# A change to a kernel

A Trainium2 kernel in raw Bass. Each change is traced through the code before it is run; then its result is given, and at the end why.

## The inputs

From the reference program:

~~~python
kernel_name = 'mk_hybrid_d2_jaxref_r8_12bae8'
~~~

The reference program's inputs, by name, type and shape:

~~~text
L0_attn_a_x: float32 [2, 512, 512]
L0_attn_a_w_q: float32 [512, 512]
L0_attn_a_w_k: float32 [512, 512]
L0_attn_a_w_v: float32 [512, 512]
L0_attn_a_w_o: float32 [512, 512]
L0_attn_b_W_in: float32 [2048, 512]
L0_attn_b_conv_w: float32 [1024, 4]
L0_attn_b_conv_b: float32 [1024]
L0_attn_b_W_x: float32 [64, 1024]
L0_attn_b_W_dt: float32 [1024, 32]
L0_attn_b_b_dt: float32 [1024]
L0_attn_b_A_log: float32 [1024, 16]
L0_attn_b_D: float32 [1024]
L0_attn_b_W_out: float32 [512, 1024]
L0_ffn_w_gate: float32 [1376, 512]
L0_ffn_b_gate: float32 [1376]
L0_ffn_w_up: float32 [1376, 512]
L0_ffn_b_up: float32 [1376]
L0_ffn_w_down: float32 [512, 1376]
L0_ffn_b_down: float32 [512]
L1_attn_a_wq: float32 [4096, 512]
L1_attn_a_wk: float32 [1024, 512]
L1_attn_a_wv: float32 [1024, 512]
L1_attn_a_wo: float32 [512, 4096]
L1_attn_b_w_gate: float32 [1376, 512]
L1_attn_b_w_up: float32 [1376, 512]
L1_attn_b_w_down: float32 [512, 1376]
L1_ffn_route_w: float32 [8, 512]
L1_ffn_A: float32 [8, 16, 512]
L1_ffn_Bw: float32 [8, 512, 16]
~~~

## The kernel

This version passes the check below. Parts that the changes do not touch are left out, as marked.

~~~python
from contextlib import ExitStack
import numpy as np
import concourse.bass as bass
from concourse import mybir
F32 = mybir.dt.float32
F32R = mybir.dt.float32r
I32 = mybir.dt.int32
BF16 = mybir.dt.bfloat16
ALU = mybir.AluOpType
ACT = mybir.ActivationFunctionType
AX = mybir.AxisListType
P = 128
B, L, H = 2, 512, 512
TT, HC = L // P, H // P
INTER = 1376
# ... lines 16 to 25 left out
A_VW = 32
BITS = 5
ARENA = 19300
TOPK = INTER // 2
TK_W = [512, 512, INTER - 1024]
LN_EPS, RMS_EPS = 1e-5, 1e-6
RING, RING_IN = 8, 4
HL = L // 2
QS = 8
def unit_names():
    names = [("aq", m) for m in range(HC)] + [("ak", m) for m in range(HC)]
    names += [("av", c) for c in range(HC)] + [("ao", c) for c in range(HC)]
    names += [(w, k) for k in range(FK) for w in ("fg", "fu", "fd")]
    names += [(w, i) for i in range(DT) for w in ("mx", "mg", "mo")]
    names += [("gv", i) for i in range(2 * HC)] + [("gk", g) for g in range(G_KV)]
    names += [(w, h) for h in range(G_KV * G_REP) for w in ("gq", "go")]
    names += [(w, j, c) for j in range(len(TK_W)) for w in ("tg", "tu") for c in range(HC)]
    names += [("td", k) for k in range(FK)]
    return names
UNIT_AT = {n: i for i, n in enumerate(unit_names())}
def schedule():
    s = []
    def ffn(b):
        s = []
        for k in range(FK + 1):
            s += [("fproj", b, k), ("fmul", b, k)] if k < FK else []
            s += [("fdown", b, k - 1)] if k else []
        return s
    def scan(b):
# ... lines 55 to 62 stand in the diff
            out.append(item)
            want = (n + 1) * len(c) // len(a)
            out += c[done:want]
            done = want
        return out
# ... lines 68 to 76 stand in the diff
    both = [("ln", 0), ("ln", 1)], [("lora", 0), ("lora", 1)]
    s += both[0] + both[1] + both[0] + [("topk", 0), ("topk", 1)] + both[0] + both[1]
    return s
def item_units(item):
    kind = item[0]
    if kind == "attn_qkv":
        return [("aq", m) for m in range(HC)] + [("ak", m) for m in range(HC)] + [("av", c) for c in range(HC)]
    if kind == "attn_out":
        return [("ao", c) for c in range(HC)]
    if kind == "fproj":
        return [("fg", item[2]), ("fu", item[2])]
    if kind == "fdown":
        return [("fd", item[2])]
    if kind == "mproj":
        return [("mx", i) for i in range(DT)]
    if kind == "mback":
        i = item[2]
        return ([("mg", i)] if i < DT else []) + ([("mo", i - 1)] if i else [])
    if kind == "gqa":
        out = [("gv", i) for i in range(2 * HC)] + [("gk", 0), ("gq", 0), ("gq", 1)]
        for h in range(GH):
            if h + 2 < GH:
                out.append(("gq", h + 2))
            if (h + 2) % G_REP == 0 and h + 2 < GH:
                out.append(("gk", (h + 2) // G_REP))
            if h % G_REP == 0 and h:
                out += [("go", h - G_REP + r) for r in range(G_REP)]
        return out + [("go", GH - G_REP + r) for r in range(G_REP)]
    if kind == "topk":
        return [(w, j, c) for j in range(len(TK_W)) for w in ("tg", "tu") for c in range(HC)] + [("td", k) for k in range(FK)]
    return []
def attention_banks():
    banks, n = {}, 0
    for g in range(-A_LEAD, A_HEADS):
        for r in range(TT):
            if g + A_LEAD < A_HEADS:
                banks[g + A_LEAD, r] = n % 2
                n += 1
            if r == 1 and turns_maxima(g):
                banks["maxima", (g + 1) // 2] = n % 2
                n += 1
    return banks
def turns_maxima(g):
    return g % 2 == 1 and 0 <= (g + 1) // 2 < A_HEADS // 2
def columns(widths):
    at, out = 0, {}
    for name, w in widths:
        out[name] = (at, at + w)
        at += w
    return out, at
CONST, CONST_W = columns([("ident", P), ("mask", P), ("key_scale", P), ("cos", L), ("sin", L), ("rev", E)])
SMALL, SMALL_W = columns([("b_gate", FK), ("b_up", FK), ("conv_w", DT * K_CONV), ("conv_b", DT), ("b_dt", DT), ("D", DT),
                          ("A_log", DT * N_ST), ("W_x", DT * 64), ("W_dt", D_IN), ("route_A", HC * (E * R_LORA + E)), ("Bw", H)])
SEMS = """const_in small_in bdown_in x_in x_out unit_in_0 unit_in_1 unit_in_2 unit_in_3
unit_hi unit_split unit_used consts_ready eps_set negA_exp dve_step act_step x_added
ln_stat ln_sqrt ln_rows ln_turned ln_hi ln_lo
a_proj a_hi a_lo a_stack_out_0 a_stack_out_1 a_stack_in_0 a_stack_in_1 a_stack_in_2 a_v a_v_kept a_ones
a_scores a_max a_max_split a_max_turned a_max_rows a_max_in_0 a_max_in_1 a_scores_T a_exp a_values a_quad_kept a_quad_turned a_normed o_turned o_hi o_lo a_out
f_gate f_up f_gated f_mul f_split f_acc
m_proj m_pad_zero m_pad m_conv m_silu m_ssm m_ssm_kept m_rms_in m_rms_sqrt m_rows m_turned m_rows_kept m_bc_out m_bc_in_0 m_bc_in_1
m_dt_pre m_dt_exp m_dt_ln m_dt_clip m_dt_sub m_dtx m_dA m_u m_h m_hc m_y m_y_kept
# ... lines 138 to 144 stand in the diff
    total, done = 0, {}
    for it in items:
        n = per.get(it[0], 0)
        if it[0] == "fdown" and it[2] == FK - 1 or it[0] == "mback" and it[2] == DT:
            n = TT
        total += n
        done[it[1]] = total if n else done.get(it[1], 0)
    return done
def hybrid_layers(nc, x_d, units_d, const_d, small_d, bdown_d, out_d):
    items = schedule()
    order = [u for it in items for u in item_units(it)]
    down_units = [u for u, name in enumerate(order) if name[0] in ("fd", "mo", "td")]
    row_done = added_by_row(items)
    first_unit, n = [], 0
    for it in items:
        first_unit.append(n)
        n += len(item_units(it))
    with ExitStack() as ctx:
        def sb(name, shape, dt=F32):
            return ctx.enter_context(nc.sbuf_tensor(name, shape, dt))
        s = {n: ctx.enter_context(nc.semaphore(n)) for n in SEMS}
        unit_in = [s["unit_in_0"], s["unit_in_1"], s["unit_in_2"], s["unit_in_3"]]
        stack_in = [s["a_stack_in_0"], s["a_stack_in_1"], s["a_stack_in_2"]]
        bc_in = [s["m_bc_in_0"], s["m_bc_in_1"]]
        max_in = [s["a_max_in_0"], s["a_max_in_1"]]
        stack_out = [s["a_stack_out_0"], s["a_stack_out_1"]]
        const = sb("const_sb", [P, CONST_W])
# ... lines 172 to 179 left out
        x = sb("x_sb", [P, B, TT, H])
        hT_hi = sb("hT_hi", [P, B, HC, L], F32R)
        hT_lo = sb("hT_lo", [P, B, HC, L], F32R)
# ... lines 183 to 190 left out
        f_hi = sb("f_hi", [P, 2, 512], F32R)
        f_lo = sb("f_lo", [P, 2, 512], F32R)
# ... lines 193 to 232 left out
        g_k_hi, g_k_lo = f_hi, f_lo
# ... lines 234 to 243 left out
        k_s, k_u, k_abs = cut("k", TT * INTER, TT), cut("k", TT * INTER, TT), cut("k", TT * INTER, TT)
        k_eq = cut("k", INTER)
        k_junk = cut("k", INTER, 2, BF16)
        k_sign = k_eq[:, :].bitcast(BF16)
        k_sum, k_low, k_high = cut("k", 2), cut("k", 1, 1, I32), cut("k", 1, 1, I32)
        k_cnt, k_drop = cut("k", TT), cut("k", TT)
        k_t, k_cand, k_ok = cut("k", TT, 1, I32), cut("k", TT, 1, I32), cut("k", TT, 1, I32)
# ... lines 251 to 256 left out
        ps = ctx.enter_context(nc.psum_tensor("ps", [P, 8, 512], F32))
# ... lines 258 to 266 left out
        def counting(eng, step=None):
            made, seen, uses = {}, {}, {}
            def did(ins, sem=None):
                sem = step if sem is None else sem
                ins.then_inc(sem, 1)
                made[sem.name] = made.get(sem.name, 0) + 1
                eng.wait_ge(sem, made[sem.name])
            def go(ins, sem=None):
                sem = step if sem is None else sem
                ins.then_inc(sem, 1)
                made[sem.name] = made.get(sem.name, 0) + 1
            def own(sem, back):
                if made.get(sem.name, 0) > back:
                    eng.wait_ge(sem, made[sem.name] - back)
            def need(sem, k=1):
                seen[sem.name] = seen.get(sem.name, 0) + k
                eng.wait_ge(sem, seen[sem.name])
# ... lines 284 to 293 left out
            return dict(did=did, go=go, own=own, need=need, reuse=reuse, f_reuse=f_reuse, skip_f=skip_f)
        block = ctx.enter_context(nc.Block())
        @block.sync
        def _(sp):
# ... lines 298 to 315 left out
            for n, it in enumerate(items):
                nxt = first_unit[n] + len(item_units(it))
                b = it[1]
                if it[0] == "attn_qkv":
                    load_units(first_unit[n] + 2 * HC)
# ... lines 321 to 323 left out
                                c["need"](sem)
# ... lines 325 to 329 left out
                elif it[0] == "attn_heads":
# ... lines 331 to 348 left out
                elif it[0] == "mturn":
# ... lines 350 to 354 left out
                elif it[0] == "scan" and it[2:] in ((0, DT - 1, 1), (1, 0, 0)):
                    load_units(first_unit[n] + RING_IN)
                    left = it[4] * QS // 2
                    sp.wait_ge(s["m_u"], (2 * b + 1) * DT * N_ST // 2 - left)
                    sp.wait_ge(s["m_hc"], (2 * b + 1) * DT * N_ST // 2 - left)
                    load_bc(b, 1, 1 - it[4])
# ... lines 361 to 363 left out
            for b in range(B):
                sp.wait_ge(s["x_added"], row_done[b])
                sp.dma_start(out_d[b].rearrange("(t p) h -> p t h", p=P), x[:, b]).then_inc(s["x_out"], 16)
            sp.wait_ge(s["x_out"], 16 * B)
        @block.gpsimd
        def _(pool):
            c = counting(pool)
            need = c["need"]
            at, ropes = {"u": 0}, {"all": 0, "q": 0}
            pool.wait_ge(s["const_in"], 16)
            def split_units(upto):
                while at["u"] < min(upto, len(order)):
                    u = at["u"]
                    raw, r = w_in[:, u % RING_IN], u % RING
                    pool.wait_ge(unit_in[u % RING_IN], 16 * (u // RING_IN + 1))
                    if u >= RING:
                        pool.wait_ge(s["unit_used"], u - RING + 1)
                    c["did"](nc.gpsimd.tensor_scalar(w_hi[:, r], raw, 1.0, 1.0, ALU.mult, ALU.mult), s["unit_hi"])
                    c["did"](nc.gpsimd.tensor_tensor(w_lo[:, r], raw, w_hi[:, r].bitcast(F32), ALU.subtract), s["unit_split"])
                    at["u"] += 1
            for n, it in enumerate(items):
                if it[0] == "scan":
                    _, b, half, i, q = it
                    split_units(min(first_unit[n] + RING - 1, first_unit[n] + 4))
                    if q == 0 and i % 2 == 0:
                        c["need"](s["m_dtx"])
                    if i == 0:
                        pool.wait_ge(bc_in[q], 16 * 4 * (2 * b + half + 1))
                    for st in range(q * QS, (q + 1) * QS, 2):
                        c["reuse"]("m_u", s["m_h"], 2, 2)
# ... lines 394 to 399 stand in the diff
                        if name[0] not in ("gk", "gq"):
                            continue
                        split_units(first_unit[n] + min(k + RING - 1, len(names)))
                        need(s["g_swap"], 2)
                        sw = g_sw[:, ropes["all"] % 2]
                        c["did"](nc.gpsimd.tensor_tensor(sw, sw, col("sin"), ALU.mult), s["g_rot"])
                        ropes["all"] += 1
                        if name[0] == "gq":
                            need(s["g_q_high"])
                            r = ropes["q"] % 2
                            c["did"](nc.gpsimd.tensor_tensor(g_q_lo[:, r], g_qk[:, r], g_q_hi[:, r].bitcast(F32), ALU.subtract), s["g_q_split"])
                            ropes["q"] += 1
                    split_units(first_unit[n] + len(names))
                else:
                    split_units(first_unit[n] + len(item_units(it)))
        @block.tensor
        def _(pe):
            c = counting(pe)
            need = c["need"]
            T = nc.tensor
            drains, drained = {}, {}
            at = {"u": 0, "owed": 0, "stacks": [0, 0, 0], "maxima": [0, 0]}
            def claim(bank, sem):
                if bank in drained:
                    pe.wait_ge(*drained[bank])
                drains[sem.name] = drains.get(sem.name, 0) + 1
                drained[bank] = (sem, drains[sem.name])
                return ps[:, bank]
            def mm(out, lhsT, rhs, start, stop, sem=None):
# ... lines 429 to 431 left out
                elif at["owed"]:
# ... lines 433 to 450 left out
            def project(bank_ap, name, b, sem):
                hi, lo = unit(name)
                for k in range(HC):
                    w = slice(k * P, (k + 1) * P)
                    mm3(bank_ap, hi[:, w], lo[:, w], hT_hi[:, b, k], hT_lo[:, b, k], k == 0, k == HC - 1,
# ... lines 456 to 468 left out
            def ln(b):
                need(s["ln_rows"], TT)
                turn_tiles(xn, s["ln_turned"], s["ln_lo"])
                need(s["ln_lo"], HC)
            def attn_qkv(b):
# ... lines 474 to 476 left out
                for t in range(TT):
                    rows(claim(t, s["a_v_kept"]), [("av", k) for k in range(HC)], hT_hi[:, b], hT_lo[:, b], t, H, s["a_v"])
                release(HC)
                need(s["a_v_kept"], TT)
            def attn_heads(b):
                if b == 0:
                    need(s["a_ones"], 2 * TT + 1)
                for g in range(-A_LEAD, A_HEADS + 2):
                    for r in range(TT):
# ... lines 486 to 497 left out
                        if 0 <= g < A_HEADS:
# ... lines 499 to 501 left out
                            bank = 2 + r // 2 * 2
                            if r % 2 == 0:
                                if bank + 1 in drained:
                                    pe.wait_ge(*drained[bank + 1])
                                claim(bank, s["a_exp"])
                                drained[bank + 1] = drained[bank]
                            mm(ps[:, bank + r % 2], a_k[0:66, g % 6, w], a_q[0:66, g % 6], True, True, s["a_scores_T"] if r % 2 else None)
                        if 0 < g <= A_HEADS:
                            head = g - 1
                            bank, rows_at = 6 + head // 4 % 2, head % 4 * A_VW
                            if r % 2 == 0:
                                need(s["a_exp"])
                            if (head % 4, r) == (0, 0):
                                claim(bank, s["a_quad_kept"])
                            ins = T.matmul(ps[rows_at:rows_at + A_VW, bank], a_v[:, r, head * A_VW:(head + 1) * A_VW],
# ... lines 517 to 524 left out
            def attn_out(b):
# ... lines 526 to 528 left out
                for t in range(TT):
                    rows(claim(4 + t % 2, s["x_added"]), [("ao", k) for k in range(HC)], a_oT_hi, a_oT_lo, t, H, s["a_out"])
                release(HC)
            def down(name, k, last, split, acc, kp=P):
                need(split)
                hi, lo = unit(name)
                for t in range(TT):
                    if k == 0:
                        claim(t, s["x_added"])
                    w = slice(t * P, (t + 1) * P)
                    mm3(ps[:, t], f_hi[0:kp, k % 2, w], f_lo[0:kp, k % 2, w], hi[0:kp], lo[0:kp], k == 0, k == last,
# ... lines 540 to 546 left out
            def mproj(b):
                for i in range(DT):
                    project(claim(4 + i % 2, s["m_pad"]), ("mx", i), b, s["m_proj"])
            def mssm(b):
# ... lines 551 to 556 left out
            def mturn(b):
# ... lines 558 to 563 left out
            def scan(b, half, i, q):
                def time_steps(i):
                    o = claim(6, s["m_dt_clip"])
                    for r in range(2):
                        mm(o[:, r * HL:(r + 1) * HL], col("W_dt", (i + r) * P, (i + r + 1) * P)[0:R_DT],
                           m_ssmT[0:R_DT, half * HL:(half + 1) * HL], True, True, s["m_dt_pre"] if r else None)
                if (half, i, q) == (0, 0, 0):
                    scan_first(b)
                if (i, q) == (0, 0):
                    time_steps(0)
                if q == 0:
                    if i % 2 and i + 1 < DT:
                        time_steps(i + 1)
                    claim(7, s["m_y_kept"])
                for st in range(q * QS, (q + 1) * QS, 2):
                    need(s["m_hc"])
                    slot = st // 2 % 2 * 2
                    mm(ps[:, 7], ident, m_hc[:, slot:slot + 2].rearrange("p a t -> p (a t)"), st == 0, st == N_ST - 2, s["m_y"])
# ... lines 582 to 587 left out
            def gqa(b):
                for half in range(2):
                    for t in range(TT):
                        rows(claim(t, s["g_v_kept"]), [("gv", half * HC + k) for k in range(HC)], hT_hi[:, b], hT_lo[:, b], t, 512, s["g_v"])
                    release(HC)
                def claim_rope(bank):
                    o = claim(bank, s["g_swap"])
                    drains["g_swap"] += 1
                    drained[bank] = (s["g_swap"], drains["g_swap"])
# ... lines 597 to 601 left out
                def scores(h):
# ... lines 603 to 607 left out
                    for t in range(TT):
                        bank, at_s = g_bank[t]
                        if t:
                            o = claim(bank, s["g_exp"]) if t > 1 else ps[:, bank]
                        else:
                            o = claim(bank, s["g_exp"])
# ... lines 614 to 633 left out
                def out_rows(g, tiles):
                    if 0 in tiles:
                        need(s["g_lo"], G_REP)
                    for t in tiles:
                        o = claim(g_out_bank[t], s["x_added"])
                        for r in range(G_REP):
                            hi, lo = unit(("go", g * G_REP + r), r)
# ... lines 641 to 663 left out
            def lora(b):
                for t in range(TT):
                    o = claim(4 + t // 2, s["l_read"]) if t % 2 == 0 else ps[:, 4 + t // 2]
                    a, w = t % 2 * EW, slice(t * P, (t + 1) * P)
                    for k in range(HC):
                        mm3(o[:, a:a + EW], hT_hi[:, b, k, w], hT_lo[:, b, k, w], ra_hi[:, k * EW:(k + 1) * EW],
# ... lines 670 to 675 left out
                for t in range(TT):
                    mm(claim(t, s["x_added"]), l_whT[:, t * P:(t + 1) * P], col("Bw"), True, True, s["l_out"])
            def topk(b):
                for j, w in enumerate(TK_W):
                    for kind, sem, drain, bank in (("tg", s["k_gate"], s["k_silu"], 0), ("tu", s["k_up"], s["k_up_kept"], 4)):
                        for t in range(TT):
                            rows(claim(bank + t, drain), [(kind, j, k) for k in range(HC)], hT_hi[:, b], hT_lo[:, b], t, w, sem)
                        release(HC)
                need(s["k_masked"], TT)
                for k in range(FK + 1):
                    if k < FK:
                        kp = min(P, INTER - k * P)
                        o = claim(4 + k % 2, s["k_lo"])
                        for t in range(TT):
                            turn(o[0:kp, t * P:(t + 1) * P], k_s[:, t, k * P:k * P + kp], s["k_turned"] if t == TT - 1 else None)
                    if k:
                        down(("td", k - 1), k - 1, FK - 1, s["k_lo"], s["k_acc"], min(P, INTER - (k - 1) * P))
            stages = dict(ln=ln, attn_qkv=attn_qkv, attn_heads=attn_heads, attn_out=attn_out, fproj=fproj, fdown=fdown, mproj=mproj, mssm=mssm, mturn=mturn,
                          scan=scan, mback=mback, gqa=gqa, lora=lora, topk=topk)
# ... lines 695 to 697 left out
            for it in items:
                if it[0] in stages:
                    stages[it[0]](*it[1:])
        @block.scalar
        def _(act):
            c = counting(act, s["act_step"])
            did, go, need, reuse = c["did"], c["go"], c["need"], c["reuse"]
            A = nc.scalar.activation
            heads_done = {"a": 0, "g": 0, "swap": 0, "counts": 0}
            def ln(b):
                need(s["ln_stat"])
                did(A(sd[:, :], mv[:, :, 1], ACT.Sqrt, bias=eps[:, 0:1]), s["ln_sqrt"])
                for k in range(HC):
                    need(s["ln_turned"])
                    did(A(hT_hi[:, b, k], ps[:, k], ACT.Copy), s["ln_hi"])
# ... lines 713 to 744 left out
            def mproj(b):
# ... lines 746 to 754 left out
            def mssm(b):
                need(s["m_rms_in"])
                did(A(m_rms, m_rms, ACT.Sqrt, bias=eps[:, 1:2]), s["m_rms_sqrt"])
            def mturn(b):
                need(s["m_turned"])
                did(A(m_ssmT[0:64, :], ps[0:64, 7], ACT.Copy), s["m_rows_kept"])
            def scan(b, half, i, q):
                def time_steps(i):
                    need(s["m_dt_pre"])
                    reuse("m_e", s["m_dt_sub"])
                    for r in range(2):
                        did(A(m_e[:, r], ps[:, 6, r * HL:(r + 1) * HL], ACT.Abs, bias=col("b_dt", i + r, i + r + 1)))
                    did(A(m_e, m_e, ACT.Exp, scale=-1.0), s["m_dt_exp"])
                    did(A(m_l, m_e, ACT.Ln, bias=1.0), s["m_dt_ln"])
                if (i, q) == (0, 0):
                    time_steps(0)
                if q == 0 and i % 2 == 0:
                    need(s["m_dtx"])
                for st in range(q * QS, (q + 1) * QS):
                    reuse("m_dA", s["m_h"], 4)
                    did(A(m_dA[:, st % 4], m_dt[:, i % 4], ACT.Exp, scale=negA[:, i * N_ST + st:i * N_ST + st + 1]), s["m_dA"])
                if q == 0 and i % 2 and i + 1 < DT:
                    time_steps(i + 1)
# ... lines 778 to 782 left out
            def gqa(b):
# ... lines 784 to 787 left out
                def swap(bank):
# ... lines 789 to 792 left out
                    did(A(sw[0:64, :], ps[64:128, bank], ACT.Copy), s["g_swap"])
                    did(A(sw[64:128, :], ps[0:64, bank], ACT.Copy), s["g_swap"])
                def exp(t):
                    bank, at_s = g_bank[t]
# ... lines 797 to 800 left out
                    did(A(g_p[t], g_s0 if t == 0 else ps[:, bank, at_s:at_s + (t + 1) * P], ACT.Exp, bias=g_sh[:, t:t + 1],
# ... lines 802 to 838 left out
            def topk(b):
                lo = 0
                for w in TK_W:
                    for t in range(TT):
                        need(s["k_gate"])
                        did(A(k_s[:, t, lo:lo + w], ps[:, t, 0:w], ACT.Silu), s["k_silu"])
                        did(A(k_abs[:, t, lo:lo + w], k_s[:, t, lo:lo + w], ACT.Abs), s["k_abs"])
                    lo += w
                first = heads_done["counts"]
                def one_bit(counts, cands):
                    act.wait_ge(s["k_cand"], cands + 1)
                    for r in range(2):
                        A(k_sign[:, r * INTER:(r + 1) * INTER], k_abs[:, 2 + r], ACT.Sign, bias=k_cand.bitcast(F32)[:, 2 + r:3 + r], scale=-1.0,
                          accum_out=k_sum[:, r:r + 1]).then_inc(s["k_count"], 1)
                    act.wait_ge(s["k_count"], counts + 2)
                one_bit(first, first // 2)
                with act.Fori(0, 30 // BITS) as r:
                    for j in range(BITS):
                        one_bit(r * (2 * BITS) + (first + 2 + 2 * j), r * BITS + (first // 2 + 1 + j))
                heads_done["counts"] += 62
                for k in range(FK):
                    kp = min(P, INTER - k * P)
                    need(s["k_turned"])
                    c["f_reuse"]()
                    did(A(f_hi[0:kp, k % 2], ps[0:kp, 4 + k % 2], ACT.Copy), s["k_hi"])
            stages = dict(ln=ln, attn_qkv=attn_qkv, attn_heads=attn_heads, attn_out=attn_out, fmul=fmul, mproj=mproj, mssm=mssm, mturn=mturn,
                          scan=scan, mback=mback, gqa=gqa, lora=lora, topk=topk)
            act.wait_ge(s["small_in"], 16)
            act.wait_ge(s["eps_set"], 2)
            did(A(negA[:, :], col("A_log"), ACT.Exp), s["negA_exp"])
            act.wait_ge(s["consts_ready"], 1)
            for it in items:
                if it[0] == "fmul" or it[0] == "mback" and it[2] < DT:
                    c["skip_f"]()
                if it[0] in stages:
                    stages[it[0]](*it[1:])
        @block.vector
        def _(dve):
            c = counting(dve, s["dve_step"])
            did, go, need, reuse = c["did"], c["go"], c["need"], c["reuse"]
            V = nc.vector
            done = {"a": 0, "g": 0, "bits": 0, "cands": 0, "swap": 0}
            own, held = c["own"], []
            def split(hi, lo, src, sem):
# ... lines 883 to 890 stand in the diff
                for t in range(TT - 1):
                    go(V.bn_aggr(mv[:, t], stat[:, t]))
                did(V.bn_aggr(mv[:, TT - 1], stat[:, TT - 1]), s["ln_stat"])
                need(s["ln_sqrt"])
                did(V.reciprocal(sd[:, :], sd[:, :]))
                for t in range(TT):
# ... lines 897 to 903 stand in the diff
                    for t in range(TT):
                        did(V.memset(heads[:, t, :, A_DK:A_DK + 1], 1.0), s["a_ones"])
                        did(V.memset(heads[:, t, :, A_DK + 1:A_VW], 0.0), s["a_ones"])
                for m in range(2 * HC):
                    need(s["a_hi"])
                    reuse(f"a_lo{m % 2}", stack_out[m % 2], 1, 4 * 16)
                    did(V.tensor_tensor(a_lo[:, m % 2], ps[:, 4 + m % 2], a_hi[:, m % 2].bitcast(F32), ALU.subtract), s["a_lo"])
            def attn_heads(b):
                if b == 0:
                    did(V.memset(a_k[64:66, :, :].bitcast(F32), 1.0), s["a_ones"])
                for g in range(-A_LEAD, A_HEADS + 3):
                    n = g + A_LEAD
                    for r in range(TT):
                        if n < A_HEADS:
                            need(s["a_scores"])
                            if n % 2 == 0 and r == 0:
                                own(s["a_max_split"], 0)
                            k = n % 2 * TT + r
                            go(V.reduce_max(a_max[:, n // 2 % 2, k:k + 1], ps[:, a_bank[n, r]], AX.X), s["a_max"])
                        if r == 0 and g > 4 and g % 4 == 1:
                            quad = (g - 5) // 4
                            dve.wait_ge(s["a_values"], A_HEADS * b + g - 1)
                            reuse("a_quad", s["a_quad_turned"])
                            did(V.tensor_copy(a_quad, ps[:, 6 + quad % 2]), s["a_quad_kept"])
                        if r == 0 and g > 4 and g % 4 == 2:
                            quad = (g - 6) // 4
                            need(s["a_quad_turned"])
                            o = ps[:, 6 + quad % 2].rearrange("p (t h d) -> p t h d", t=TT, h=4)
                            did(V.reciprocal(a_inv.rearrange("p (t h) -> p t h", t=TT), o[:, :, :, A_DK]))
                            did(V.tensor_tensor(a_o[:, :, 64 * quad:64 * quad + 64].rearrange("p t (h d) -> p t h d", h=4), o[:, :, :, 0:A_DK],
                                                across(a_inv.rearrange("p (t h) -> p t h", t=TT), A_DK), ALU.mult), s["a_normed"])
                    if n < A_HEADS and n % 2 == 1:
                        top, hl = a_max[:, n // 2 % 2], a_max_hl[:, n // 2 % 2]
                        own(s["a_max"], 0)
                        reuse("a_max_hl", s["a_max_turned"], 2)
                        did(V.tensor_scalar(hl[:, 0:8], top, -1.0, None, ALU.mult))
                        did(V.scalar_tensor_tensor(hl[:, 8:16], top, -1.0, hl[:, 0:8].bitcast(F32), ALU.mult, ALU.subtract), s["a_max_split"])
            def attn_out(b):
                for k in range(HC):
                    need(s["o_hi"])
                    did(V.tensor_tensor(a_oT_lo[:, k], ps[:, k], a_oT_hi[:, k].bitcast(F32), ALU.subtract), s["o_lo"])
# ... lines 945 to 951 left out
            def fmul(b, k):
                if k == 0:
                    for t in range(TT):
                        did(V.tensor_tensor(x[:, b, t], x[:, b, t], bdown[:, :], ALU.add))
                need(s["f_gated"])
                need(s["f_up"])
                did(V.scalar_tensor_tensor(f_s[:, :], ps[:, 5], col("b_up", k, k + 1), f_g[:, :], ALU.add, ALU.mult), s["f_mul"])
                c["f_reuse"]()
                split(f_hi[:, k % 2], f_lo[:, k % 2], f_s[:, :], s["f_split"])
# ... lines 961 to 963 left out
            def mproj(b):
                did(V.memset(m_pad[:, :, 0:K_CONV - 1], 0.0), s["m_pad_zero"])
                for i in range(DT):
# ... lines 967 to 971 left out
                    did(V.tensor_scalar(acc, m_pad[:, i % 2, 0:L], w[0], col("conv_b", i, i + 1), ALU.mult, ALU.add))
                    for j in range(1, K_CONV):
                        did(V.scalar_tensor_tensor(acc, m_pad[:, i % 2, j:j + L], w[j], acc, ALU.mult, ALU.add),
                            s["m_conv"] if j == K_CONV - 1 else None)
            def mssm(b):
                need(s["m_ssm"])
                did(V.tensor_copy(m_ssm, ps[:, 6, 0:TT * 64].rearrange("p (t f) -> p t f", t=TT)), s["m_ssm_kept"])
                did(V.tensor_tensor(m_sq, m_ssm, m_ssm, ALU.mult))
                parts = ((0, R_DT), (R_DT, R_DT + N_ST), (R_DT + N_ST, R_DT + 2 * N_ST))
                for k, (lo, hi) in enumerate(parts):
                    ms = m_rms[:, k * TT:(k + 1) * TT]
                    did(V.reduce_sum(ms, m_sq[:, :, lo:hi], AX.X))
                    did(V.tensor_scalar(ms, ms, 1.0 / (hi - lo), None, ALU.mult), s["m_rms_in"] if k == 2 else None)
                need(s["m_rms_sqrt"])
                did(V.reciprocal(m_rms, m_rms))
                for k, (lo, hi) in enumerate(parts):
                    did(V.tensor_tensor(m_ssm[:, :, lo:hi], m_ssm[:, :, lo:hi], across(m_rms[:, k * TT:(k + 1) * TT], hi - lo),
                                        ALU.mult), s["m_rows"] if k == 2 else None)
            def scan(b, half, i, q):
                tokens = slice(half * HL, (half + 1) * HL)
                def time_steps_1(i):
                    need(s["m_dt_exp"])
                    for r in range(2):
                        go(V.tensor_scalar(m_dt[:, i % 4 + r], ps[:, 6, r * HL:(r + 1) * HL], col("b_dt", i + r, i + r + 1), 0.0,
                                           ALU.add, ALU.max), s["m_dt_clip"] if r else None)
                    did(V.tensor_scalar(m_v, m_e, 1.0, 1.0, ALU.add, ALU.subtract))
                    did(V.tensor_tensor(m_v, m_v, m_e, ALU.subtract))
                def time_steps_2(i):
                    dt = m_dt[:, i % 4:i % 4 + 2]
                    need(s["m_dt_ln"])
                    did(V.tensor_tensor(m_v, m_l, m_v, ALU.subtract), s["m_dt_sub"])
                    did(V.tensor_tensor(dt, dt, m_v, ALU.add))
                    did(V.tensor_tensor(m_dtx[:, i % 4:i % 4 + 2], dt, m_xs[:, i:i + 2, tokens], ALU.mult), s["m_dtx"])
                def skip():
# ... lines 1006 to 1008 left out
                    did(V.scalar_tensor_tensor(y, y, col("D", pi, pi + 1), ps[:, 7, 0:HL], ALU.mult, ALU.add))
                    did(V.tensor_tensor(y, y, ps[:, 7, HL:L], ALU.add), s["m_y_kept"])
                def times_c(st):
                    slot = st // 2 % 2 * 2
                    reuse("m_hc", s["m_y"], 2)
                    own(s["m_h"], 0 if st == (q + 1) * QS - 2 else 1)
                    if half == 0:
                        at = i * N_ST + st
                        go(V.tensor_copy(m_last[:, at:at + 2].unsqueeze(2), m_h[:, slot:slot + 2, HL - 1:HL]))
                    go(V.tensor_tensor(m_hc[:, slot:slot + 2], m_h[:, slot:slot + 2], m_bc[:, N_ST + st:N_ST + st + 2], ALU.mult), s["m_hc"])
# ... lines 1019 to 1021 left out
                for st in range(q * QS, (q + 1) * QS, 2):
                    slot = st // 2 % 2 * 2
                    need(s["m_u"])
                    own(s["m_hc"], 0)
                    for r in range(2):
                        need(s["m_dA"])
                        at = i * N_ST + st + r
                        go(V.tensor_tensor_scan(m_h[:, slot + r], m_dA[:, slot + r], m_u[:, slot + r],
                                                m_last[:, at:at + 1] if half else 0.0, ALU.mult, ALU.add), s["m_h"])
# ... lines 1031 to 1034 left out
                    if q == 1 and i % 2 and i + 1 < DT:
                        if st == QS:
                            time_steps_1(i + 1)
                        elif st == QS + 4:
                            time_steps_2(i + 1)
                times_c((q + 1) * QS - 2)
                own(s["m_hc"], 0)
# ... lines 1042 to 1045 left out
            def mback(b, i):
                if i < DT:
                    need(s["f_gated"])
                    did(V.tensor_tensor(f_s[:, :], m_xs[:, i], f_g[:, :], ALU.mult), s["f_mul"])
                    c["f_reuse"]()
                    split(f_hi[:, i % 2], f_lo[:, i % 2], f_s[:, :], s["f_split"])
                else:
                    add_accumulators(b, s["f_acc"])
            def gqa(b):
                def times_cos(out, bank, sem):
                    need(sem)
                    did(V.tensor_tensor(out, ps[:, bank], col("cos"), ALU.mult), s["g_cos"])
                def rope(out, part):
                    need(s["g_rot"])
                    did(V.tensor_tensor(out, part, g_sw[:, done["swap"] % 2], ALU.add), s["g_roped"])
                    done["swap"] += 1
                def rope_k(g):
# ... lines 1063 to 1065 left out
                    did(V.tensor_tensor(g_k0_lo[:, g], k0, g_k0_hi[:, g].bitcast(F32), ALU.subtract))
                    go(V.tensor_scalar(g_kk[:, 0:SYS], g_kk[:, 0:SYS], 0.5, None, ALU.mult))
                    did(V.tensor_scalar(g_kk[:, SYS:IMG], g_kk[:, SYS:IMG], 1.5, None, ALU.mult))
# ... lines 1069 to 1073 left out
                def top(t, src=None):
                    bank, at_s = g_bank[t]
                    return V.reduce_max(g_max[:, t:t + 1], ps[:, bank, at_s:at_s + (t + 1) * P] if src is None else src, AX.X)
                def shifts(t):
                    pair = slice(t, t + 2)
                    did(V.tensor_scalar(g_sh[:, pair], g_max[:, pair], -G_HD ** -0.5, None, ALU.mult), s["g_shift"])
                def norms(t):
                    need(s["g_exp"], 2)
                    did(V.reciprocal(g_inv[:, t:t + 2], g_sum[:, t:t + 2]))
                    go(V.tensor_scalar(g_p[t], g_p[t], g_inv[:, t:t + 1], None, ALU.mult), s["g_p"])
                    go(V.tensor_scalar(g_p[t + 1], g_p[t + 1], g_inv[:, t + 1:t + 2], None, ALU.mult), s["g_p"])
# ... lines 1085 to 1090 left out
                def values_low(h):
                    need(s["g_hi"])
                    did(V.tensor_tensor(g_a_lo[:, h % G_REP], ps[:, 6], g_a_hi[:, h % G_REP].bitcast(F32), ALU.subtract), s["g_lo"])
                def add(t):
# ... lines 1095 to 1101 left out
                for h in range(GH):
                    adds = h % G_REP == 1 and h > 1
                    need(s["g_scores"])
                    go(top(1))
                    did(V.tensor_tensor(g_s0, ps[:, 0, 0:P], col("key_scale"), ALU.mult))
                    did(V.tensor_tensor(g_s0, g_s0, col("mask"), ALU.add))
                    did(top(0, g_s0))
                    shifts(0)
                    if adds:
                        add(0)
                    need(s["g_scores"])
                    go(top(2))
# ... lines 1114 to 1119 left out
                    if adds:
                        add(1)
                    norms(2)
                    if adds:
                        add(2)
                        add(3)
# ... lines 1126 to 1136 left out
                for t in range(TT):
                    add(t)
            def lora(b):
# ... lines 1140 to 1145 left out
                did(V.tensor_tensor(l_rank, l_eq, col("rev").unsqueeze(1).broadcast_to([P, TT, E]), ALU.mult))
                did(V.reduce_max(l_first, l_rank, AX.X))
                did(V.tensor_tensor(l_hot, l_rank, across(l_first, E), ALU.is_equal))
                did(V.tensor_tensor(l_hot, l_hot, across(l_max, E), ALU.mult))
                for t in range(TT):
                    did(V.tensor_tensor(l_wh[:, t].rearrange("p (e r) -> p e r", e=E), l_h[:, t, 0:er].rearrange("p (e r) -> p e r", e=E),
                                        across(l_hot[:, t], R_LORA), ALU.mult), s["l_wh"] if t == TT - 1 else None)
# ... lines 1153 to 1155 left out
            def topk(b):
                lo = 0
                for w in TK_W:
                    for t in range(TT):
                        need(s["k_up"])
                        need(s["k_silu"])
                        did(V.tensor_tensor(k_u[:, t, lo:lo + w], ps[:, 4 + t, 0:w], k_s[:, t, lo:lo + w], ALU.mult), s["k_up_kept"])
                    lo += w
                need(s["k_abs"], TT * len(TK_W))
                did(V.memset(k_t, 0))
                for j in range(BITS):
                    go(V.memset(k_bit[:, j:j + 1], 1 << 30 - j))
                did(V.memset(k_ok, 0))
                cands, steps, counts = done["cands"], done["bits"], 2 * done["cands"]
                def one_bit(j, cands, steps, counts):
                    V.tensor_scalar(k_cand, k_t, k_bit[:, j:j + 1], None, ALU.bitwise_or).then_inc(s["k_cand"], 1)
                    dve.wait_ge(s["k_cand"], cands + 1)
                    for t in range(2):
                        V.tensor_scalar(k_junk[:, t], k_abs[:, t], k_cand.bitcast(F32)[:, t:t + 1], None, ALU.is_lt, ALU.add,
                                        accum_out=k_cnt[:, t:t + 1]).then_inc(s["k_bits"], 1)
                    dve.wait_ge(s["k_bits"], steps + 2)
                    V.tensor_scalar(k_ok[:, 0:2], k_cnt[:, 0:2], TOPK - 0.5, -1.0, ALU.is_lt, ALU.mult).then_inc(s["k_bits"], 1)
                    dve.wait_ge(s["k_count"], counts + 2)
                    V.tensor_scalar(k_ok[:, 2:4], k_sum, 2.0 * TOPK - INTER - 0.5, -1.0, ALU.is_lt, ALU.mult).then_inc(s["k_bits"], 1)
                    dve.wait_ge(s["k_bits"], steps + 4)
                    V.scalar_tensor_tensor(k_t, k_ok, k_bit[:, j:j + 1], k_t, ALU.bitwise_and, ALU.bitwise_or).then_inc(s["k_bits"], 1)
                    dve.wait_ge(s["k_bits"], steps + 5)
                def next_bits(shift, steps):
                    V.tensor_scalar(k_bit, k_bit, shift, None, ALU.logical_shift_right).then_inc(s["k_bits"], 1)
                    dve.wait_ge(s["k_bits"], steps + 1)
                one_bit(0, cands, steps, counts)
                next_bits(1, steps + 5)
                with dve.Fori(0, 30 // BITS) as r:
                    for j in range(BITS):
                        one_bit(j, r * BITS + (cands + 1 + j), r * (5 * BITS + 1) + (steps + 6 + 5 * j), r * (2 * BITS) + (counts + 2 + 2 * j))
                    next_bits(BITS, r * (5 * BITS + 1) + (steps + 6 + 5 * BITS))
                done["cands"] += 31
                done["bits"] += 6 + 30 // BITS * (5 * BITS + 1)
                thr = k_t.bitcast(F32)
                for t in range(2, TT):
                    th, up = thr[:, t:t + 1], k_ok[:, t:t + 1]
                    did(V.tensor_scalar(k_junk[:, 0], k_abs[:, t], th, None, ALU.is_le, ALU.add, accum_out=k_cnt[:, t:t + 1]))
                    did(V.tensor_scalar(up, k_cnt[:, t:t + 1], TOPK - 0.5, None, ALU.is_lt))
                    did(V.tensor_scalar(k_low, k_t[:, t:t + 1], 0xFFFF, None, ALU.bitwise_and))
                    did(V.tensor_scalar(k_high, k_t[:, t:t + 1], 16, None, ALU.logical_shift_right))
                    did(V.tensor_tensor(k_low, k_low, up, ALU.add))
                    did(V.tensor_scalar(up, k_low, 16, None, ALU.logical_shift_right))
                    did(V.tensor_tensor(k_high, k_high, up, ALU.add))
                    did(V.tensor_scalar(k_low, k_low, 0xFFFF, None, ALU.bitwise_and))
                    did(V.tensor_scalar(k_high, k_high, 16, None, ALU.logical_shift_left))
                    did(V.tensor_tensor(k_t[:, t:t + 1], k_high, k_low, ALU.bitwise_or))
                for t in range(TT):
                    th = thr[:, t:t + 1]
                    did(V.tensor_scalar(k_junk[:, 0], k_abs[:, t], th, None, ALU.is_lt, ALU.add, accum_out=k_cnt[:, t:t + 1]))
                    did(V.tensor_scalar(k_drop[:, t:t + 1], k_cnt[:, t:t + 1], -1.0, TOPK + 0.5, ALU.mult, ALU.add))
# ... lines 1211 to 1223 stand in the diff
            did(V.memset(eps[:, 0:1], LN_EPS), s["eps_set"])
            did(V.memset(eps[:, 1:2], RMS_EPS), s["eps_set"])
            dve.wait_ge(s["const_in"], 16)
            dve.wait_ge(s["small_in"], 16)
            dve.wait_ge(s["bdown_in"], 16)
            dve.wait_ge(s["x_in"], 32)
            did(V.tensor_copy(ident_r[:, :], ident))
            did(V.tensor_copy(mask_r[:, :], col("mask")))
            split(ra_hi[:, :], ra_lo[:, :], col("route_A"), None)
            dve.wait_ge(s["negA_exp"], 1)
            did(V.tensor_scalar(negA[:, :], negA[:, :], -1.0, None, ALU.mult), s["consts_ready"])
            for it in items:
                if it[0] in stages:
                    stages[it[0]](*it[1:])
def unit_block(name, w):
    def out_tile(m, rows):
        part = np.zeros((P, H), np.float32)
        part[:rows.shape[0]] = rows
        return part.T.reshape(HC, P, P).transpose(1, 0, 2).reshape(P, HC * P)
    def in_rows(cols):
        part = np.zeros((P, 512), np.float32)
        part[:cols.shape[1], :cols.shape[0]] = cols.T
        return part
    kind, k = name[0], name[1]
    r = slice(k * P, (k + 1) * P)
    if kind in ("aq", "ak", "fg", "fu", "mx", "gq", "gk"):
        src = w[dict(aq="L0_attn_a_w_q", ak="L0_attn_a_w_k", fg="L0_ffn_w_gate", fu="L0_ffn_w_up", mx="L0_attn_b_W_in",
# ... lines 1251 to 1254 left out
    if kind in ("av", "ao", "fd", "mo", "go", "td"):
        src = w[dict(av="L0_attn_a_w_v", ao="L0_attn_a_w_o", fd="L0_ffn_w_down", mo="L0_attn_b_W_out", go="L1_attn_a_wo",
# ... lines 1257 to 1263 left out
    return in_rows(src[k * 512:k * 512 + TK_W[k], c])
# ... lines 1265 to 1318 left out
~~~

## The check

Each version is built for the chip and then run in the instruction-level simulator with its race detector on. The run must end, and the outputs must be finite and agree with the reference within bounds. A version can fail by a data race, a semaphore race, a deadlock, NaN or inf, wrong values, a read of memory that it has not written, or a refusal by the build. The simulator fills memory that was never written with NaN and refuses most reads of bytes that still belong to an earlier tile. The race detector takes semaphore waits and drains, with what follows from them, as order. Queue order serves between TensorE's matmuls and transposes, except in the row-tile case below; on another engine it does not order a compute instruction's write after an earlier compute instruction's read, whatever the distance. It also counts as data races, when nothing orders them, two engines on one PSUM bank and 32-partition quadrant, reads included; two matmuls from different row tiles of one tiling mode into one bank and quadrant; and two Pool instructions in which different Q7 cores both read or both write the same 16 partitions, the cores being counted from each operand's start partition. A wait on an engine's compute instruction covers its earlier compute instructions. Most reads of SBUF or PSUM bytes last written under another tensor's name are refused, padding included.

## Change 1, to the kernel above

~~~diff
--- before.py
+++ after.py
@@ -55,8 +55,8 @@
         return [("scan", b, half, i, q) for half in range(2) for i in range(DT) for q in range(N_ST // QS)]
     def back(b):
         return [("mback", b, i) for i in range(DT + 1)]
-    def front(b, c):
-        return [("mproj", b), ("mssm", b)] + c[:3] + [("mturn", b)] + c[3:]
+    def front(b):
+        return [("mproj", b), ("mssm", b), ("mturn", b)]
     def mix(a, c):
         out, done = [], 0
         for n, item in enumerate(a):
@@ -68,9 +68,9 @@
     s += [("ln", 0), ("attn_qkv", 0), ("ln", 1), ("attn_heads", 0), ("attn_out", 0)]
     s += [("attn_qkv", 1), ("ln", 0), ("attn_heads", 1), ("attn_out", 1)]
     s += ffn(0)[:1] + [("ln", 1)] + ffn(0)[1:]
-    s += ffn(1)[:1] + [("ln", 0)] + ffn(1)[1:2] + front(0, ffn(1)[2:8]) + mix(scan(0), ffn(1)[8:])
+    s += ffn(1)[:1] + [("ln", 0)] + ffn(1)[1:2] + front(0) + mix(scan(0), ffn(1)[2:])
     s += back(0)[:1] + [("ln", 1)] + back(0)[1:]
-    s += [("ln", 0)] + front(1, ffn(0)[:6]) + mix(scan(1), ffn(0)[6:])
+    s += front(1) + [("ln", 0)] + mix(scan(1), ffn(0))
     s += back(1)[:1] + [("ln", 0)] + back(1)[1:]
     s += [("ln", 1)] + ffn(1) + [("ln", 1)]
     s += [("gqa", 0), ("gqa", 1)]
@@ -138,7 +138,7 @@
 g_v g_v_kept g_k g_q g_swap g_cos g_rot g_roped g_q_high g_k_split g_q_split g_scores g_shift g_exp g_p g_turned g_pT_act g_pT_dve
 g_values g_hi g_lo g_out
 l_h l_read l_wh l_turned l_kept l_out
-k_bits k_cand k_count k_gate k_up k_silu k_up_kept k_abs k_masked k_turned k_hi k_lo k_acc
+k_bits k_cand k_count k_mask k_gate k_up k_silu k_up_kept k_abs k_masked k_turned k_hi k_lo k_acc
 """.split()
 def added_by_row(items):
     per = dict(attn_out=TT, gqa=TT * G_KV, lora=TT, topk=TT)
@@ -394,6 +394,12 @@
                         slot = st // 2 % 2 * 2
                         c["did"](nc.gpsimd.tensor_tensor(m_u[:, slot:slot + 2], m_dtx[:, i % 4].unsqueeze(1).broadcast_to([P, 2, HL]),
                                                       m_bc[:, st:st + 2], ALU.mult), s["m_u"])
+                elif it[0] == "topk":
+                    split_units(first_unit[n] + 2 * len(TK_W) * HC)
+                    for t in range(TT):
+                        need(s["k_mask"])
+                        c["did"](nc.gpsimd.tensor_tensor(k_s[:, t], k_u[:, t], k_abs[:, t], ALU.mult), s["k_masked"])
+                    split_units(first_unit[n] + len(item_units(it)))
                 elif it[0] == "gqa":
                     names = item_units(it)
                     for k, name in enumerate(names):
@@ -883,8 +889,9 @@
                 did(V.tensor_copy(hi, src))
                 did(V.tensor_tensor(lo, src, hi.bitcast(F32), ALU.subtract), sem)
             def add_rows(b, t, bank):
-                did(V.tensor_tensor(x[:, b, t], x[:, b, t], ps[:, bank], ALU.add), s["x_added"])
+                go(V.tensor_tensor(x[:, b, t], x[:, b, t], ps[:, bank], ALU.add), s["x_added"])
             def ln(b):
+                own(s["x_added"], 0)
                 for t in range(TT):
                     go(V.bn_stats(stat[:, t], x[:, b, t]))
                 own(s["dve_step"], 0)
@@ -897,7 +904,7 @@
                     go(V.tensor_scalar(xn[:, t], x[:, b, t], mv[:, t, 0:1], sd[:, t:t + 1], ALU.subtract, ALU.mult), s["ln_rows"])
                 for k in range(HC):
                     need(s["ln_hi"])
-                    did(V.tensor_tensor(hT_lo[:, b, k], ps[:, k], hT_hi[:, b, k].bitcast(F32), ALU.subtract), s["ln_lo"])
+                    go(V.tensor_tensor(hT_lo[:, b, k], ps[:, k], hT_hi[:, b, k].bitcast(F32), ALU.subtract), s["ln_lo"])
             def attn_qkv(b):
                 if b == 0:
                     heads = a_v.rearrange("p t (h d) -> p t h d", h=A_HEADS)
@@ -1211,13 +1218,12 @@
                     did(V.tensor_scalar(k_eq, k_abs[:, t], th, None, ALU.is_equal))
                     did(V.tensor_tensor_scan(k_s[:, t], k_eq, k_eq, 0.0, ALU.add, ALU.max))
                     did(V.scalar_tensor_tensor(k_eq, k_s[:, t], k_drop[:, t:t + 1], k_eq, ALU.is_gt, ALU.mult))
-                    did(V.scalar_tensor_tensor(k_eq, k_abs[:, t], th, k_eq, ALU.is_gt, ALU.add))
-                    did(V.tensor_tensor(k_s[:, t], k_u[:, t], k_eq, ALU.mult), s["k_masked"])
+                    did(V.scalar_tensor_tensor(k_abs[:, t], k_abs[:, t], th, k_eq, ALU.is_gt, ALU.add), s["k_mask"])
                 for k in range(FK):
                     kp = min(P, INTER - k * P)
                     need(s["k_hi"])
                     c["f_reuse"]()
-                    did(V.tensor_tensor(f_lo[0:kp, k % 2], ps[0:kp, 4 + k % 2], f_hi[0:kp, k % 2].bitcast(F32), ALU.subtract), s["k_lo"])
+                    go(V.tensor_tensor(f_lo[0:kp, k % 2], ps[0:kp, 4 + k % 2], f_hi[0:kp, k % 2].bitcast(F32), ALU.subtract), s["k_lo"])
                 add_accumulators(b, s["k_acc"])
             stages = dict(ln=ln, attn_qkv=attn_qkv, attn_heads=attn_heads, attn_out=attn_out, fmul=fmul, fdown=fdown, mproj=mproj, mssm=mssm,
                           scan=scan, mback=mback, gqa=gqa, lora=lora, topk=topk)
~~~

### Trace

1. The diff in order.
- `front` loses its FFN argument, so mssm and mturn become adjacent. Row 0 uses `front(0) + mix(scan(0), ffn(1)[2:])`.
- Row 1 uses `front(1) + [("ln", 0)] + mix(scan(1), ffn(0))`. The items touch banks 0-7, the unit order, x, hT and the m_ buffers.
- SEMS gains `k_mask`.
- Pool gains a topk branch: it reads `k_u` and `k_abs`, writes `k_s`, waits on `k_mask` and increments `k_masked`.
- DVE `add_rows` changes from `did` to `go`, and `ln` starts with `own(s["x_added"], 0)`.
- `ln_lo` changes from `did` to `go`.
- In topk the mask is written into `k_abs[:, t]`, and the multiply by `k_u` leaves DVE.
- `k_lo` changes from `did` to `go`.

2. Row 0 schedule. `ffn(1)` is fproj0, fmul0, fproj1, fmul1, fdown0 and so on. Before and after, fmul0 precedes mproj(0). The three items once placed between mssm and mturn now follow the first scan items. Is `f_hi[:, 0]`, split at fmul0, overwritten before fdown0? The printed front code writes m_pad, acc, m_ssm, m_sq, m_rms and m_ssmT, and no f buffer. PE mproj claims 4 and 5, ACT mturn reads bank 7, and DVE mssm reads bank 6. Each claim waits on the bank's recorded drain. Closed.

3. Row 1 schedule. `mproj(1)` reads `hT[:, 1]`, written by the ln(1) after `back(0)[:1]`, so its source is ready. ln(0) needs x row 0 from back(0). DVE runs back(0) first, and ln waits for every `x_added`. ffn(0) reads `hT[:, 0]` only after that ln. ln(0) used to stand between back(0) and mproj(1); does its removal expose a write of `m_xs`? DVE mback reads `m_xs[:, i]` under `did`, and the conv follows in the same queue with its own waits, so a silu that follows `m_conv` is ordered after those reads. ACT's own mproj lines are left out.

4. Does ln(0), now between mturn(1) and scan(1), disturb live data? It uses banks 0-3, xn, stat, mv and sd. mturn uses bank 7, and scan uses 6 and 7. Banks 0-3 last held the back(0) accumulators, and claims wait on `x_added`. m_ssmT, m_xs and m_bc are live there. Where xn lies is left out. It already coexists with the attention data, since ln(0) stands between attn_qkv(1) and attn_heads(1), and with m_xs inside back(0), but m_ssmT is not live there. Nothing printed shows an overlap.

5. Deadlock by units. At a scan item Pool splits to `first_unit[n] + 4`. The last such u is first_unit+3, whose `unit_used` wait is first_unit+3-8+1 = first_unit-4, all units of earlier items. At `(0, DT-1, 1)` sync first loads to `first_unit[n] + 4`, then waits for m_u = (2b+1)·DT·8 - 4, the total before that item. At `(1, 0, 0)` `left` is 0 and the wait is for all of half 0. Both are produced from units already loaded. The denser mix moves FFN items but keeps these relations, and `want` reaches `len(c)` at the last scan item, so none is lost. ACT and PE share the order mssm, mturn, ln, and DVE has no mturn. No cycle appears.

6. `add_rows` with `go`. Can a later read of x overtake the add? ln waits `own(x_added, 0)`. The other reader is fmul at k = 0. ffn(0) first has ln(1) before fmul(0,0), after attn_out. ffn(1) has ln(0) before fmul(1,0). ffn(0) in the second mix has ln(0), and the final ffn(1) has ln(1). The wait covers both rows. Repeated adds of one t in gqa have `did` instructions from norms and shifts between them, and a wait on an engine's later instruction covers the earlier add. lora and topk rows are separated by ln. PE reuse of a bank waits on the x_added count through `drained`, and the output DMA waits on `row_done`. Closed.

7. `ln_lo` with `go`. PE waits `need(s["ln_lo"], HC)` before use, and banks are claimed through ln_lo. Does a later x write race the xn instruction's read of x, which formerly had the `did` after it? `need(s["ln_hi"])` follows ACT, which waits for ln_turned, which PE produces after `need(s["ln_rows"], TT)`; that chain covers all four xn instructions. ACT's copy of bank k+1 and DVE's read of bank k are in different banks. The hT_lo overwrite follows PE's turn, which is behind PE's earlier reads in the queue.

8. `k_lo` with `go`. f_lo slot k%2 is rewritten at k+2 after `f_reuse`. That helper's lines are left out, but it serves f_hi on ACT too; a slot's matmuls run only after `need(split)` on k_lo, so a wait for them includes the old write. The bank 4+k%2 claim waits on k_lo, and ACT's next read of that bank follows the new transpose.

9. topk mask, t = 0. DVE writes the scan to `k_s[:, 0]`, reads it into k_eq, then writes `k_abs[:, 0] = (k_abs > th) + k_eq`, all `did`. Input and output coincide element by element. Pool waits k_mask = 1, which covers k_u as well, and writes `k_s[:, 0]` while DVE works on t = 1; the slices are disjoint. Is k_abs still read elsewhere? ACT's Sign reads ended before `k_count`, which DVE waited for, and t = 2, 3 use their own slices. At t = 3 k_masked is 4, meeting PE's `need(..., TT)`. The value is k_u times 0 or 1, as before. The operands are fp32 in SBUF at partition 0, legal on Pool.

10. Second topk. k_mask runs 5 to 8, and `seen` persists. ACT rewrites k_s and k_abs after k_gate, issued by PE after its k_masked wait, which orders Pool's reads and writes first. DVE's k_u write follows k_up by the same chain. `k_masked` has a single incrementer, Pool.

11. Pool splits 2·3·4 = 24 gate and up units first, then waits for k_mask. DVE needs only those 24 to produce the mask. The td units are split afterwards, and PE asks for them after k_masked. No cycle. One more semaphore leaves the list below the 256 on the core, of which some are reserved.

12. Weighing. The riskiest new access is Pool's write of `k_s[:, t]` against DVE's scan use and PE's transpose; the k_mask wait and `need(s["k_masked"], TT)` close it. The moved ln(0) leaves a small doubt through unprinted buffer placement. No printed line leads to a failure, so a pass is expected.

Verdict before the run: it passes the check (chance of passing: 83 in 100).

### Result

The version passed the check.

## Why change 1 passed

A near version failed with a data race:

~~~text
RaceCondition: Single-core race (core 0)
READ(x_sb) without proper synchronization with prior op WRITE(x_sb) which is DVE instruction #466, but this READ is only synchronized with DVE instructions through #465.
Prior Instruction I-24749 : DVE TensorTensor wait:S[a_out]>=7 out=[dt.float32@x_sb_set+3072:[[4096, 128], [1, 512]]] in=[dt.float32@x_sb_set+3072:[[4096, 128], [1, 512]], dt.float32@ps_set+2048:[[4096, 128], [1, 512]]] op=AluOpType.add  update:S[x_added]++1
Current Instruction I-24754 : DVE BNStats out=[dt.float32@stat_set+12:[[24, 128], [1, 6]]] in=[dt.float32@x_sb_set+3072:[[4096, 128], [1, 512]]]  update:S[dve_step]++1
~~~

From that version to this one:

~~~diff
--- before.py
+++ after.py
@@ -892,4 +892,5 @@
                 go(V.tensor_tensor(x[:, b, t], x[:, b, t], ps[:, bank], ALU.add), s["x_added"])
             def ln(b):
+                own(s["x_added"], 0)
                 for t in range(TT):
                     go(V.bn_stats(stat[:, t], x[:, b, t]))
~~~

The most fragile point is `add_rows`. The change turns its `did` into `go`, so DVE no longer waits for the add to x before it moves on. The passing kernel was protected by the wait inside `did`. Now `own(s["x_added"], 0)` at the head of `ln` does that work.

The near version lacks only this line. Its message pairs the add at `x_sb_set+3072` with `BNStats`. In elements, 3072 = (1·4 + 2)·512, so this is row 1, t = 2. `ps_set+2048` is bank 4, and `stat_set+12` is stat slot 2. `S[a_out]>=7` places the add in `attn_out(1)`, so the reader is the `ln(1)` that follows it.

DVE is synchronized through #465, likely the t = 1 add. The t = 3 add waits for a_out 8, and PE reaches those matmuls only after `claim(5, s["x_added"])` has waited for t = 1. Nothing covers #466 itself. With the added line DVE waits for x_added 8, four adds from each `attn_out`, before the first `bn_stats`.

The deciding rule comes from the message: a DVE read needs synchronization with the earlier DVE write. The Trainium skill's VectorE page agrees: it measured stale same-engine reads without a semaphore and says the DRAIN does not make them safe.

The other `fmul` and output readers of x come after such an `ln` or after the `row_done` wait.

The trace in hindsight. The forecast was right. Step 6 decided it: it asked whether a later read of x could overtake the add and closed this with `own(x_added, 0)`, the very line the near version lacks. Step 4 rested on left-out placement of xn and m_ssmT, step 8 on the left-out `f_reuse`, and step 3 on ACT's left-out mproj lines. For the simulator, the pass settles these doubts, the denser unit order and the Pool write of `k_s`. A run on a chip was not run.

To carry over. When a helper that updates a tensor in place stops waiting on its own DVE instruction, list each later reader of that tensor on DVE and find the semaphore wait that covers the last update, not only those that other engines' handshakes happen to cover.
